# A change to a kernel

A Trainium2 kernel in raw Bass. Each change is traced through the code before it is run; then its result is given, and at the end why.

## The inputs

From the reference program:

~~~python
kernel_name = 'mk_gnn_preln_d4_gnn_r8_636a00'
~~~

The reference program's inputs, by name, type and shape:

~~~text
x: float32 [6250, 128]
src: int32 [106250]
dst: int32 [106250]
edge_attr3_4x1: float32 [106250, 4, 1]
edge_type_64: int32 [106250]
edge_weight1: float32 [106250, 1]
L0_gnn_W_self0: float32 [128, 128]
L0_gnn_W_neigh0: float32 [128, 128]
L0_gnn_b0: float32 [128]
L0_gnn_W_self1: float32 [128, 128]
L0_gnn_W_neigh1: float32 [128, 128]
L0_gnn_b1: float32 [128]
L0_gnn_W_self2: float32 [128, 128]
L0_gnn_W_neigh2: float32 [128, 128]
L0_gnn_b2: float32 [128]
L1_gnn_coeffs_t: float32 [3]
L1_gnn_lin_weight: float32 [3, 128, 128]
L1_gnn_lin_bias: float32 [3, 128]
L1_gnn_att_src: float32 [3, 1, 4, 32]
L1_gnn_att_dst: float32 [3, 1, 4, 32]
L3_gnn_weight: float32 [16, 128, 128]
L3_gnn_w_comp: float32 [64, 16]
L3_gnn_h_bias: float32 [128]
L3_gnn_loop_weight: float32 [128, 128]
~~~

## The kernel

This version passes the check below. Parts that the changes do not touch are left out, as marked.

~~~python
from contextlib import ExitStack
import concourse.bass as bass
from concourse import mybir
F32 = mybir.dt.float32
BF16 = mybir.dt.bfloat16
I32 = mybir.dt.int32
ALU = mybir.AluOpType
ACT = mybir.ActivationFunctionType
AX = mybir.AxisListType.X
P = 128
NODES = 6250
FEAT = 128
HEADS = 4
HC = FEAT // HEADS
EDGES = 106250
RELS = 64
BASES = 16
COEFS = 3
BLOCKS = -(-NODES // P)
LAST = NODES - (BLOCKS - 1) * P
ROWS = BLOCKS * P
EP = P
EC = -(-EDGES // EP)
CT = 10
CU = 6
CHUNKS = -(-EC // (CT * CU)) * CU
CI = CHUNKS // CU
CB = CT * BLOCKS
EW = CHUNKS * CT
SU = 10
SI = -(-EC // SU)
SPARE = EP * EC - EDGES
LIVE = EC - SPARE
PART_RUNS = [(0, 112), (112, P - 1)]
UNROLL = 16
HALF = UNROLL // 2
MAX_TILES = (EDGES + BLOCKS * P) // P
TILES = -(-MAX_TILES // UNROLL) * UNROLL
ITERS = TILES // UNROLL
RING = 4
W = 8
AUX = FEAT + HEADS
GB = 7
GI = BLOCKS // GB
BIG = float(2.0 ** 100)
TINY = float(2.0 ** -126)
LN_EPS = 1e-5
SLOPE = 0.2
assert 0 <= SPARE < EC and CI * CU * CT == EW and EC <= EW and GB * GI == BLOCKS
assert TILES % 8 == 0 and TILES // 8 <= P and CB <= 512
SUMS = ["sage0 F", "sage1 F", "sage2 F", "gat F",
        "rk0 F", "rk0 R", "rk1 F", "rk1 R", "rk2 F", "rk2 R", "rk3 F", "rk3 R", "rel F"]
SCALED = SUMS[3:]
ROWS_NAMED = ["sage0 F", "rk0 F", "rk0 R", "rel F"]
QUAD = 4
QUADS = TILES // QUAD
QRING = 4
WINDOW = 8
WINDOWS = TILES // WINDOW
SLOTS = 9
SLOT_BANKS = 3
PAD_BLOCKS = 44
assert TILES % PAD_BLOCKS == 0 and PAD_BLOCKS < BLOCKS
SUM_WORDS = (BLOCKS + SLOTS - 1) * AUX
WHOLE = [(0, BLOCKS)]
SEVENTHS = [(n * GB, (n + 1) * GB) for n in range(GI)]
THIRDS = [(0, 17), (17, 33), (33, BLOCKS)]
TABLES = {"sage0": WHOLE, "sage1": SEVENTHS, "sage2": SEVENTHS, "gat": SEVENTHS, "peak": WHOLE,
          "rk0": WHOLE, "rk1": THIRDS, "rk2": THIRDS, "rk3": THIRDS}
PAUSES = {"sage0 F": 5, "sage1 F": 4, "sage2 F": 14, "peak F": SI - 23}
def gnn_kernel(nc, x, src, dst, edge_attr, edge_type, edge_weight, W_self0, W_neigh0, b0, W_self1,
               W_neigh1, b1, W_self2, W_neigh2, b2, coeffs, lin_weight, lin_bias, att_src, att_dst,
               rel_weight, w_comp, h_bias, loop_weight, out):
    with ExitStack() as ctx:
        def sb(name, shape, dt=F32):
            return ctx.enter_context(nc.sbuf_tensor(name, shape, dt))
        def sem(name):
            return ctx.enter_context(nc.semaphore(name))
        def dram(name, shape, dt=F32):
            return nc.dram_tensor(name, shape, dt, kind="Internal").ap()
# ... lines 81 to 89 left out
        X = sb("X", [P, BLOCKS, FEAT])
        H = sb("H", [P, BLOCKS, FEAT])
        work = sb("work", [P, 2 * SUM_WORDS])
        K = work[:, 0:BLOCKS * FEAT].rearrange("p (b f) -> p b f", f=FEAT)
        sums_flat = {"R": work[:, 0:SUM_WORDS], "F": work[:, SUM_WORDS:]}
        SUM_OF = {key: flat.rearrange("p (b f) -> p b f", f=AUX)[:, 0:BLOCKS, :] for key, flat in sums_flat.items()}
        ACC, ACC_R = SUM_OF["F"], SUM_OF["R"]
        lists = {"F": sb("list_F", [P, TILES, W]), "R": sb("list_R", [P, TILES, W])}
        rows_of_list = {"F": sb("rows_F", [P, TILES], I32), "R": sb("rows_R", [P, TILES], I32)}
        slot_of = {"F": sb("slot_F", [1, TILES], I32), "R": sb("slot_R", [1, TILES], I32)}
        rows = sb("rows", [P, UNROLL, AUX])
        onehot = sb("onehot", [P, UNROLL, P])
        iota_i = sb("iota_i", [P, P], I32)
        part_i = sb("part_i", [P, 1], I32)
        iota = sb("iota", [P, P])
# ... lines 105 to 107 left out
        ident = sb("ident", [P, P])
# ... lines 109 to 119 left out
        PEAK = sb("PEAK", [P, BLOCKS, HEADS])
        ADM = sb("ADM", [P, BLOCKS, 2 * HEADS])
        REC = sb("REC", [P, BLOCKS, HEADS])
# ... lines 123 to 139 left out
        PARTS = 3
        NV = PARTS * 2 * HEADS
        groups_bf = hflat[:, 0:2 * RING * P].bitcast(BF16)
        onehot4 = groups_bf[:, 0:2 * RING * P].rearrange("p (s t e) -> p s t e", s=2, t=RING)
        member4 = groups_bf[:, 2 * RING * P:].rearrange("p (s t e) -> p s t e", s=2, t=RING)
        at = 2 * RING * P
        ADM_PARTS = hflat[:, at:at + BLOCKS * NV // 2].bitcast(BF16).rearrange("p (b k h) -> p b k h", b=BLOCKS, k=PARTS)
# ... lines 147 to 152 left out
        W_REL = work[:, 0:RELS * FEAT]
        W_MIX = work[:, 2048:2048 + RELS * FEAT]
        K_LAST = work[:, 8704:8704 + BLOCKS * FEAT].rearrange("p (b f) -> p b f", f=FEAT)
        SQ = 4 * 512
        stage = lists["R"][:, :, :].rearrange("p t w -> p (t w)")[:, 0:3 * SQ].rearrange("p (s n) -> p s n", s=3)
        bases_sb = work[0:BASES, 2048 + RELS * FEAT:2048 + RELS * FEAT + 4096].rearrange("b (i o) -> b i o", o=32)
        def place(at, n, dt=F32, p=EP):
            v = work[0:p, at:at + n]
            return v if dt == F32 else v.bitcast(dt)
# ... lines 162 to 171 left out
        earlier, ones, zeros = (work[:, at:at + n // 2].bitcast(BF16) for at, n in ((EW * 15, P), (EW * 15 + 64, P), (EW * 15 + 128, 512)))
# ... lines 173 to 175 left out
        member_bf = work[0:EP, 850:850 + CU * CB // 2].bitcast(BF16).rearrange("p (s n) -> p s n", s=CU)
        rank_t = work[0:EP, 2330:2330 + CB]
        carry = work[:, 2830:2830 + BLOCKS]
# ... lines 179 to 186 left out
        tile_slot_i = work[:, 11516:11524].bitcast(I32)
        tile_cmp = work[:, 11100:11100 + 8 * BLOCKS].rearrange("p (t b) -> p t b", b=BLOCKS)
        ps = ctx.enter_context(nc.psum_tensor("ps", [P, 8, 512], F32))
        half_of = [ps[:, SLOT_BANKS * n:SLOT_BANKS * (n + 1), :] for n in range(2)]
        raw_blank = sem("raw_blank")
        spare_ready = sem("spare_ready")
        raw_loaded = sem("raw_loaded")
# ... lines 194 to 215 left out
        sums_clear = sem("sums_clear")
# ... lines 217 to 221 left out
        quad_summed = sem("quad_summed")
        window_summed = sem("window_summed")
        window_stored = sem("window_stored")
# ... lines 225 to 230 left out
        share_members = sem("share_members")
        rows_turned = sem("rows_turned")
# ... lines 233 to 259 left out
        written = sem("written")
        def quads_before(name):
            return QUADS * SUMS.index(name)
        def windows_before(name):
            return WINDOWS * SUMS.index(name)
        def quad_of_rows(q):
            return rows[:, q % QRING * QUAD:(q % QRING + 1) * QUAD, :].rearrange("p t f -> p (t f)")
        def quad_there(name, q):
            return 16 * (1 if name == "gat F" else QUAD) * (q // QRING + 1)
        def table_at(eng, name):
            eng.wait_ge(table_written, 16 * parts_through(name))
        def parts_through(name):
            names = list(TABLES)
            return sum(len(TABLES[other]) for other in names[:names.index(name) + 1])
        def blocks_of_tiles(engine, t):
            _, values = nc.values_load_multi_w_load_instructions(
                block_of[0:1, t:t + UNROLL], engines=(engine,), min_val=0, max_val=BLOCKS - 1,
                skip_runtime_bounds_check_because="each is a count of BLOCKS - 1 comparisons")
            return values
        def blocks_of_body(engine, i):
            _, values = nc.values_load_multi_w_load_instructions(
                block_of[0:1, bass.ds(i * UNROLL, UNROLL)], engines=(engine,), min_val=0, max_val=BLOCKS - 1,
                skip_runtime_bounds_check_because="each is a count of BLOCKS - 1 comparisons")
            return values
        def firsts_of(engine, key, w, n):
            _, values = nc.values_load_multi_w_load_instructions(
                slot_of[key][0:1, w * WINDOW:(w + n) * WINDOW].rearrange("o (w j) -> o w j", j=WINDOW)[:, :, 0], engines=(engine,),
                min_val=0, max_val=(BLOCKS - 1) * AUX,
                skip_runtime_bounds_check_because="each is AUX times a count of BLOCKS - 1 comparisons")
            return values
        def slots_of(engine, key, w):
            _, values = nc.values_load_multi_w_load_instructions(
                slot_of[key][0:1, w * WINDOW + 1:(w + 1) * WINDOW], engines=(engine,),
                min_val=0, max_val=2 * 512 + AUX,
                skip_runtime_bounds_check_because="each block has a tile, so that eight tiles in a row are of eight blocks in a row at most")
            return values
# ... lines 296 to 318 left out
            def load_list(k, key):
                for q in range(SU):
                    sp.wait_ge(scattered[q], 16 * len(range(q, EC, SU)) * (k + 1))
                sp.dma_start(lists[key][:, :, :].rearrange("p t w -> p (t w)"),
                             list_dram[key][0:P * TILES, :].rearrange("(p t) w -> p (t w)", p=P)).then_inc(list_loaded, 16)
# ... lines 324 to 385 left out
            def scatter(key, c):
                pool.indirect_dma_start(out=list_dram[key], out_offset=bass.IndirectOffsetOnAxis(ap=to_row[key][:, c:c + 1], axis=0),
                                        in_=lists[key][0:EP, c, :], in_offset=None).then_inc(scattered[c % SU], 16)
# ... lines 389 to 395 left out
            def gathers(name, from_table):
                key, n0 = name[-1], quads_before(name)
                for q in range(QUADS):
                    if n0 + q >= QRING:
                        pool.wait_ge(quad_summed, n0 + q - QRING + 1)
                    for s in range(QUAD):
                        t = q * QUAD + s
                        pool.indirect_dma_start(out=rows[:, t % UNROLL, 0:FEAT], out_offset=None, in_=from_table,
                                                in_offset=bass.IndirectOffsetOnAxis(ap=rows_of_list[key][:, t:t + 1], axis=0)
                                                ).then_inc(quad_landed[name][q % QRING], 16)
            def peak_gathers():
                for q in range(QUADS):
                    if q >= QRING:
                        pool.wait_ge(spilled[q % QRING], 16 * (q // QRING))
                        pool.wait_ge(alphas_moved, q - QRING + 1)
                    for s in range(QUAD):
                        t = q * QUAD + s
                        pool.indirect_dma_start(out=rows[:, t % UNROLL, :], out_offset=None, in_=gat_table,
                                                in_offset=bass.IndirectOffsetOnAxis(ap=rows_of_list["F"][:, t:t + 1], axis=0)
                                                ).then_inc(peak_landed[q % QRING], 16)
# ... lines 416 to 438 left out
        def _(act):
# ... lines 440 to 447 left out
            for view, arr in loads:
                act.dma_start(view, arr).then_inc(weights_loaded, 16)
            act.sem_inc(shares_exp, 1)
            def store_window(key, w, m0, firsts):
                act.wait_ge(window_summed, m0 + w + 1)
                nc.scalar.copy(sums_flat[key][:, bass.ds(firsts[w % 10], SLOTS * AUX)].rearrange("p (k f) -> p k f", k=SLOT_BANKS),
                               half_of[w % 2][:, :, 0:SLOTS * AUX // SLOT_BANKS]).then_inc(window_stored, 1)
            def store_windows(name):
                key, m0 = name[-1], windows_before(name)
                for w in range(WINDOWS):
                    if w % 10 == 0:
                        firsts = firsts_of(mybir.EngineType.Activation, key, w, 10)
                    store_window(key, w, m0, firsts)
            def root_of(k):
                act.wait_ge(variance, k + 1)
                nc.scalar.sqrt(stat[:, 2, :], stat[:, 1, :]).then_inc(root, 1)
            def peak_pass():
                for q in range(QUADS):
                    act.wait_ge(alphas_moved, q + 1)
                    if q >= 2:
                        act.wait_ge(peak_summed, q - 1)
                    for t in range(q * QUAD, (q + 1) * QUAD):
                        for h in range(HEADS - 1):
                            ins = nc.scalar.mul(diag[:, t % (2 * QUAD), h, :], ident[:, :], share[:, t, h:h + 1])
                        ins.then_inc(diag_ready, 1)
            def share_and_sums():
                m0 = windows_before("gat F")
                for i in range(ITERS + 2):
                    for g in range(UNROLL // RING):
                        if i < ITERS:
                            act.wait_ge(rows_turned, i * (UNROLL // RING) + g + 3)
                            nc.scalar.copy(member4[:, g % 2, :, :].rearrange("p t e -> p (t e)"), ps[:, 7, :]).then_inc(turned_copied, 1)
                        if g == 0 and 1 <= i <= ITERS:
                            act.wait_ge(shares_raw, i)
                            nc.scalar.activation(share[:, (i - 1) * UNROLL:i * UNROLL, :], alpha16[:, 1, :, :], ACT.Exp).then_inc(shares_exp, 1)
                        if g % 2 and i >= 2:
                            w = (i - 2) * 2 + g // 2
                            if w % 10 == 0:
                                firsts = firsts_of(mybir.EngineType.Activation, "F", w, 10)
                            store_window("F", w, m0, firsts)
            def copy_turned(k):
                c = GI * k
                for g in range(GI):
                    act.wait_ge(dense_turned, c + g + 1)
                    if g >= 2:
                        act.wait_ge(dense_out, c + g - 1)
                    for n in range(2 if k < 3 else 1):
                        ins = nc.scalar.copy(turned[g % 2][n][:, :, :].rearrange("p g f -> p (g f)"),
                                             ps[:, 2 * n:2 * n + 2, :].rearrange("p k f -> p (k f)")[:, 0:GB * P])
                    ins.then_inc(dense_copied, 1)
# ... lines 498 to 506 left out
            share_and_sums()
            root_of(2)
            for k in range(4):
                for key in "FR":
                    store_windows(f"rk{k} {key}")
            root_of(3)
            for g in range(GI):
                act.wait_ge(dense_turned, GI * 4 + g + 1)
                nc.scalar.copy(H[:, g * GB:(g + 1) * GB, :].rearrange("p g f -> p (g f)"),
                               ps[:, g % 4 * 2:g % 4 * 2 + 2, :].rearrange("p k f -> p (k f)")[:, 0:GB * P]).then_inc(dense_copied, 1)
            store_windows("rel F")
        class Steps:
            def __init__(self, dve):
                self.dve, self.n, self.reg, self.per = dve, 0, None, 0
            def __call__(self, ins, wait=True):
                self.n += 1
                ins.then_inc(step, 1)
                if wait:
                    self.dve.wait_ge(step, self.n if self.reg is None else self.reg * self.per + (self.n - self.skipped))
            def enter(self, reg, per, start=0):
                self.reg, self.per, self.n0, self.skipped = reg, per, self.n, per * start
            def leave(self, trips):
                assert self.n - self.n0 == self.per, (self.n - self.n0, self.per)
                self.n = self.n0 + self.per * trips
                self.reg = None
        @block.vector
        def _(dve):
            v = nc.vector
            def move(into, of):
                return v.tensor_scalar(into, of, 1.0, None, ALU.mult)
            st = Steps(dve)
# ... lines 538 to 541 left out
            dve.wait_ge(iotas, 5)
            st(v.tensor_copy(iota[:, :], iota_i[:, :]), False)
            st(v.tensor_copy(iota_bf[:, :], iota_i[:, :]), False)
            st(v.tensor_copy(part[:, :], part_i[:, :]), False)
            st(v.tensor_copy(tile_no, tile_no_i))
            v.tensor_scalar(ident[:, :], iota[:, :], part[:, 0:1], None, ALU.is_equal).then_inc(consts, 1)
            v.tensor_scalar(earlier[:, :], iota[:, :], part[:, 0:1], None, ALU.is_gt).then_inc(consts, 1)
            v.memset(ones[:, :], 1.0).then_inc(consts, 1)
            v.memset(zeros[:, :], 0.0).then_inc(consts, 1)
# ... lines 551 to 555 left out
                st(v.tensor_copy(lists[key][:, :, 0], rows_of_list["F"][:, :]), False)
                if key == "F":
                    st(v.tensor_scalar(lists[key][:, :, 1], rows_of_list["F"][:, :], float(RELS), None, ALU.mult), False)
# ... lines 559 to 563 left out
            def blocks_of_nodes(key, near):
                st(v.tensor_scalar(key_t, near, 7, None, ALU.arith_shift_right))
                st(v.tensor_copy(hi_f[key], key_t))
# ... lines 567 to 581 left out
            def members(key, i, t, m0):
                dve.wait_ge(chunk_summed, i * CU + (m0 + t + 1))
                hi = hi_f[key][:, bass.ds(i * CU * CT + t * CT, CT)].unsqueeze(2).to_broadcast([EP, CT, BLOCKS])
                v.tensor_tensor(member_bf[:, t, :].rearrange("p (c b) -> p c b", b=BLOCKS), hi,
                                iota[0:EP, 0:BLOCKS].unsqueeze(1).to_broadcast([EP, CT, BLOCKS]),
                                ALU.is_equal).then_inc(chunk_members, 1)
            blocks_of_nodes("F", dst_i)
            for k, key in enumerate("FR"):
# ... lines 590 to 625 left out
                with dve.Fori(0, CI) as i:
# ... lines 627 to 629 left out
                    for t in range(CU):
                        dve.wait_ge(chunk_summed, i * CU + (m0 + t + 1 + CU))
                        rank3 = rank_t.rearrange("p (c b) -> p c b", b=BLOCKS)
                        st(v.tensor_tensor(rank3, ps[0:EP, t % 3, 0:CB].rearrange("p (c b) -> p c b", b=BLOCKS),
                                           carry[0:EP, :].unsqueeze(1).to_broadcast([EP, CT, BLOCKS]), ALU.add))
                        st(v.tensor_tensor(rank_t, rank_t, member_bf[:, t, :], ALU.mult))
                        st(v.tensor_reduce(pos_f[:, t * CT:(t + 1) * CT], rank3, AX, ALU.add), False)
                        v.tensor_tensor(carry, carry, ps[:, 3 + t % 3, 0:BLOCKS], ALU.add).then_inc(chunk_ranked, 1)
                        dve.wait_ge(chunk_ranked, i * CU + (k * CHUNKS + t + 1 + 2))
                    st(v.tensor_copy(key_n, pos_f))
# ... lines 640 to 660 left out
            def name_rows(key, word):
                if word == 1:
                    v.tensor_copy(rows_of_list[key][:, :], lists[key][:, :, 1]).then_inc(rows_named, 1)
                else:
                    v.tensor_copy(rows_of_list[key][:, :], lists[key][:, :, 0]).then_inc(rows_named, 1)
            def wide(a):
                return a.unsqueeze(2).to_broadcast([P, BLOCKS, FEAT])
            def heads(a):
                return a.rearrange("p b (h c) -> p (b h) c", c=HC)
            def over_heads(a):
                return a.rearrange("p b h -> p (b h)").unsqueeze(2).to_broadcast([P, BLOCKS * HEADS, HC])
            def norm_relu(k, K=K, parts=()):
# ... lines 673 to 680 left out
                for lo, hi in parts:
                    v.scalar_tensor_tensor(out=H[:, lo:hi, :], in0=H[:, lo:hi, :], scalar=0.0,
                                           in1=stat[:, 3, lo:hi].unsqueeze(2).to_broadcast([P, hi - lo, FEAT]), op0=ALU.max, op1=ALU.mult).then_inc(dense_in, 1)
                if parts:
                    return None
                return v.scalar_tensor_tensor(out=H[:, :, :], in0=H[:, :, :], scalar=0.0, in1=wide(stat[:, 3, :]), op0=ALU.max, op1=ALU.mult)
            def members_of_window(name, w):
                m0, L = windows_before(name), lists[name[-1]]
                if m0 + w >= 2:
                    dve.wait_ge(window_stored, m0 + w - 1)
                for q in (2 * w, 2 * w + 1):
                    slots = slice(q % QRING * QUAD, (q % QRING + 1) * QUAD)
                    v.tensor_tensor(onehot[:, slots, :], iota[:, :].unsqueeze(1).to_broadcast([P, QUAD, P]),
                                    L[:, q * QUAD:(q + 1) * QUAD, 2].unsqueeze(2).to_broadcast([P, QUAD, P]),
                                    ALU.is_equal).then_inc(quad_members, 1)
            def scale_quad(name, q, weights, aux):
                slots, tiles = slice(q % QRING * QUAD, (q % QRING + 1) * QUAD), slice(q * QUAD, (q + 1) * QUAD)
                dve.wait_ge(quad_landed[name][q % QRING], quad_there(name, q))
                if aux is not None:
                    st(move(rows[:, slots, FEAT:AUX], aux[:, tiles, :]), False)
                at = rows[:, slots, 0:FEAT]
                if weights is None:
                    v.tensor_tensor(at, at, lists[name[-1]][:, tiles, 7].unsqueeze(2).to_broadcast([P, QUAD, FEAT]), ALU.mult).then_inc(quad_scaled, 1)
                else:
                    at = at.rearrange("p t (h c) -> p t h c", c=HC)
                    v.tensor_tensor(at, at, weights[:, tiles, :].unsqueeze(3).to_broadcast([P, QUAD, HEADS, HC]), ALU.mult).then_inc(quad_scaled, 1)
            def sums_begin(name):
                v.memset(SUM_OF[name[-1]][:, 0, :], 0.0).then_inc(sums_clear, 1)
                members_of_window(name, 0)
            def sums_end(name):
                dve.wait_ge(window_stored, windows_before(name) + WINDOWS)
            def block_sums(name, weights=None, aux=None):
                sums_begin(name)
                for w in range(WINDOWS):
                    if name in SCALED:
                        scale_quad(name, 2 * w, weights, aux)
                    if w + 1 < WINDOWS:
                        members_of_window(name, w + 1)
                    if name in SCALED:
                        scale_quad(name, 2 * w + 1, weights, aux)
                sums_end(name)
            def dense(k):
                pair, c = k < 3, GI * k
                def mean_of(g):
                    blocks = slice(g * GB, (g + 1) * GB)
                    if g >= 2:
                        dve.wait_ge(dense_turned, c + g - 1)
                    v.tensor_tensor(means[g % 2][:, :, :], ACC[:, blocks, 0:FEAT],
                                    rdeg[:, blocks].unsqueeze(2).to_broadcast([P, GB, FEAT]), ALU.mult).then_inc(dense_in, 1)
                if pair:
                    mean_of(0)
                    mean_of(1)
                else:
                    dve.sem_inc(dense_in, GI)
                for g in range(GI):
                    dve.wait_ge(dense_out, c + g + 1)
                    hv, bank = H[:, g * GB:(g + 1) * GB, :], 4 + g % 2 * 2
                    done = v.tensor_tensor(hv, ps[:, bank:bank + 2, :].rearrange("p k f -> p (k f)")[:, 0:GB * P].rearrange("p (g f) -> p g f", f=FEAT),
                                           bias[:, k, :].unsqueeze(1).to_broadcast([P, GB, FEAT]), ALU.add)
                    done.then_inc(dense_read, 1)
                    if pair and g + 2 < GI:
                        mean_of(g + 2)
                    if k != 2:
                        dve.wait_ge(dense_read, c + g + 1)
                    if k < 2:
                        v.tensor_scalar(hv, hv, 0.0, None, ALU.max).then_inc(table_ready, 1)
                    elif not pair:
                        dve.sem_inc(table_ready, 1)
                dve.wait_ge(dense_read, c + GI)
            dve.wait_ge(x_loaded, 32)
            dve.wait_ge(blocks_written, 48)
            norm_relu(0, ACC[:, :, 0:FEAT]).then_inc(table_ready, 1)
            for g in range(FEAT // 8):
                dve.wait_ge(rel_mixed, g + 1)
                v.tensor_copy(W_MIX.rearrange("p (r o) -> p o r", o=FEAT)[:, g * 8:(g + 1) * 8, :],
                              ps[:, 6 + g % 2, :].rearrange("p (o r) -> p o r", r=RELS)).then_inc(rel_copied, 1)
            dve.wait_ge(list_loaded, 16)
            st(v.tensor_copy(rows_of_list["F"][:, :], lists["F"][:, :, 1]))
            v.tensor_scalar(rows_of_list["F"][:, :], rows_of_list["F"][:, :], 6, None, ALU.arith_shift_right).then_inc(rows_named, 1)
            st(v.memset(rows[:, :, FEAT:], 1.0), False)
            dve.wait_ge(rel_kept, 16)
            for k in range(3):
                block_sums(f"sage{k} F")
                if k == 0:
                    st(v.tensor_scalar(rdeg[:, :], ACC[:, :, FEAT], 1.0, None, ALU.max))
# ... lines 766 to 776 left out
            st(v.memset(ADM[:, :, HEADS:], -BIG))
            v.tensor_scalar(never, ident[:, :], -BIG, None, ALU.mult).then_inc(peak_consts, 1)
            dve.wait_ge(blocks_loaded, 48)
            def peak_largest(q, j, blk):
                dve.wait_ge(peak_read, q + 1)
                if q or j:
                    dve.wait_ge(peak_added, q * QUAD + j)
                at = ADM[:, bass.ds(blk, 1), HEADS:].rearrange("p b h -> p (b h)")
                v.tensor_tensor(at, at, peak4[:, q % 2, j * HEADS:(j + 1) * HEADS], ALU.max).then_inc(peak_added, 1)
            def peak_operands(q, between):
                slots, tiles = slice(q % 2 * QUAD, (q % 2 + 1) * QUAD), slice(q * QUAD, (q + 1) * QUAD)
                node = lists["F"][:, tiles, 2].unsqueeze(2).to_broadcast([P, QUAD, P])
# ... lines 789 to 799 left out
            def peaks_of(q):
                dve.wait_ge(peak_summed, q + 1)
                v.tensor_reduce(peak4[:, q % 2, :], ps[:, q % 2 * QUAD:(q % 2 + 1) * QUAD, :].rearrange("p k (h e) -> p (k h) e", h=HEADS),
                                AX, ALU.max).then_inc(peak_read, 1)
# ... lines 804 to 806 left out
                def between(j):
                    if q >= 2:
                        peak_largest(q - 2, j, blk[(q - 2) % QRING * QUAD + j])
# ... lines 810 to 819 left out
            table_at(dve, "peak")
            st(v.tensor_tensor(PEAK[:, :, :], ADM[:, :, HEADS:], ADM[:, :, 0:HEADS], ALU.add))
            st(v.scalar_tensor_tensor(out=ADM[:, :, HEADS:], in0=PEAK[:, :, :], scalar=SLOPE, in1=PEAK[:, :, :], op0=ALU.mult, op1=ALU.max))
            st(v.tensor_copy(ident_bf, ident[:, :]), False)
            st(v.tensor_copy(ADM_PARTS[:, :, 0, :], ADM[:, :, :]))
            st(v.tensor_tensor(adm_rest, ADM[:, :, :], ADM_PARTS[:, :, 0, :], ALU.subtract))
            st(v.tensor_copy(ADM_PARTS[:, :, 1, :], adm_rest))
            st(v.tensor_tensor(adm_rest, adm_rest, ADM_PARTS[:, :, 1, :], ALU.subtract))
            st(v.tensor_copy(ADM_PARTS[:, :, 2, :], adm_rest))
            def members_of(i, g):
                dve.wait_ge(rows_turned, i * (UNROLL // RING) + g + 1)
                v.tensor_tensor(onehot4[:, g % 2, :, :], iota[:, :].unsqueeze(1).to_broadcast([P, RING, P]),
                                lists["F"][:, i * UNROLL + g * RING:i * UNROLL + (g + 1) * RING, 2].unsqueeze(2).to_broadcast([P, RING, P]),
                                ALU.is_equal).then_inc(share_members, 1)
            def exponents(i):
                dve.wait_ge(fetched, i + 1)
                v.tensor_copy(parts16.rearrange("p t k h -> p (t k h)"), ps[:, 6, 0:UNROLL * NV]).then_inc(fetch_read, 1)
                dve.wait_ge(fetch_read, i + 2)
                st(v.tensor_tensor(adm16, parts16[:, :, 2, :], parts16[:, :, 1, :], ALU.add))
                st(v.tensor_tensor(adm16, adm16, parts16[:, :, 0, :], ALU.add))
                dve.wait_ge(shares_exp, i + 1)
                st(v.tensor_tensor(alpha16[:, 0, :, :], share[:, i * UNROLL:(i + 1) * UNROLL, :], adm16[:, :, 0:HEADS], ALU.add))
                st(v.scalar_tensor_tensor(out=alpha16[:, 1, :, :], in0=alpha16[:, 0, :, :], scalar=SLOPE, in1=alpha16[:, 0, :, :], op0=ALU.mult, op1=ALU.max))
                st(v.tensor_tensor(alpha16[:, 1, :, :], alpha16[:, 1, :, :], adm16[:, :, HEADS:], ALU.subtract))
                v.tensor_scalar(alpha16[:, 1, :, :], alpha16[:, 1, :, :], 0.0, None, ALU.min).then_inc(shares_raw, 1)
# ... lines 845 to 867 left out
            v.tensor_scalar(H[:, BLOCKS - 1, :], H[:, BLOCKS - 1, :], valid[:, 0:1], None, ALU.mult).then_inc(table_ready, 1)
            dve.wait_ge(table_ready, parts_through("rk0"))
            st(v.tensor_tensor(X[:, :, :], X[:, :, :], H[:, :, :], ALU.add))
            for k in range(4):
                if k:
                    table_at(dve, f"rk{k}")
                for key in "FR":
                    if k == 0 and key == "R":
                        dve.wait_ge(list_loaded, 32)
                        name_rows("R", 0)
                    attr = lists[key][:, :, 3:3 + HEADS]
                    block_sums(f"rk{k} {key}", weights=attr, aux=attr if k == 0 else None)
                n = AUX if k == 0 else FEAT
                for lo, hi in THIRDS:
                    A, count = ACC[:, lo:hi, 0:FEAT], hi - lo
                    st(v.tensor_tensor(ACC[:, lo:hi, 0:n], ACC[:, lo:hi, 0:n], ACC_R[:, lo:hi, 0:n], ALU.add))
                    if k == 0:
                        st(v.tensor_scalar(REC[:, lo:hi, :], ACC[:, lo:hi, FEAT:AUX], TINY, None, ALU.max))
                        st(v.reciprocal(REC[:, lo:hi, :], REC[:, lo:hi, :]))
# ... lines 887 to 890 left out
                    if k < 3:
                        v.tensor_tensor(A, A, H[:, lo:hi, :], ALU.add).then_inc(table_ready, 1)
                    else:
                        st(v.tensor_tensor(X[:, lo:hi, :], X[:, lo:hi, :], A, ALU.add))
# ... lines 895 to 900 left out
            for u in range(4):
                dve.wait_ge(rel_product, u + 1)
                if u == 3:
                    dve.wait_ge(rel_written[0], 16)
                v.tensor_copy(stage[:, u % 3, :], ps[:, 4 * (u % 2):4 * (u % 2) + 4, :].rearrange("p k f -> p (k f)")).then_inc(rel_staged, 1)
            def three_blocks(i, last):
                for n in range(12):
                    dve.wait_ge(rel_product, i * 12 + (5 + n))
                    dve.wait_ge(rel_written[(n + 1) % 3], i * 64 + 16 * ((4 + n) // 3))
                    v.tensor_copy(stage[:, (n + 1) % 3, :], ps[:, 4 * (n % 2):4 * (n % 2) + 4, :].rearrange("p k f -> p (k f)")).then_inc(rel_staged, 1)
                    if n % 4 == 3 and not last:
                        move(held[:, n // 4, :], H[:, bass.ds(i * 3 + (4 + n // 4), 1), :].rearrange("p b f -> p (b f)")).then_inc(block_held, 1)
            with dve.Fori(0, (BLOCKS - 1) // 3 - 1) as i:
                three_blocks(i, False)
            three_blocks((BLOCKS - 1) // 3 - 1, True)
            dve.wait_ge(rel_staged, 4 * BLOCKS)
            for g in range(GI):
                dve.wait_ge(dense_out, GI * 4 + g + 1)
                bank = g % 4 * 2
                v.tensor_tensor(H[:, g * GB:(g + 1) * GB, :], ps[:, bank:bank + 2, :].rearrange("p k f -> p (k f)")[:, 0:GB * P].rearrange("p (g f) -> p g f", f=FEAT),
                                bias[:, 4, :].unsqueeze(1).to_broadcast([P, GB, FEAT]), ALU.add).then_inc(loop_added, 1)
            dve.wait_ge(loop_added, GI)
            block_sums("rel F")
            for lo, hi in THIRDS:
                A, xv = ACC[:, lo:hi, 0:FEAT], X[:, lo:hi, :]
                st(v.tensor_tensor(A, A, H[:, lo:hi, :], ALU.add))
                v.scalar_tensor_tensor(out=xv, in0=A, scalar=0.0, in1=xv, op0=ALU.max, op1=ALU.add).then_inc(result_ready, 1)
        @block.tensor
        def _(pe):
# ... lines 930 to 933 left out
            for k in range(2):
                mm(ps[:, 6, 0:CB], ones[0:EP, :], zeros[0:EP, 0:CB], start=True, stop=False)
                with pe.Fori(0, CI) as i:
                    for t in range(CU):
                        pe.wait_ge(chunk_members, i * CU + (2 * k * CHUNKS + t + 1))
                        mm(ps[:, 6, 0:CB], ones[0:EP, :], member_bf[:, t, :], start=False, stop=False, skip_group_check=True).then_inc(chunk_summed, 1)
                mm(ps[:, 6, 0:CB], ones[0:EP, :], zeros[0:EP, 0:CB], start=False, stop=True).then_inc(counts_closed, 1)
                with pe.Fori(0, CI) as i:
                    for t in range(CU):
# ... lines 943 to 955 left out
            pe.wait_ge(gat_mixed, 4)
            tr(ps[:, 7, 0:FEAT], mean[:, 0, :], ident[:, :]).then_inc(gat_turned, 1)
            for g in range(FEAT // 8):
                pe.wait_ge(bases_loaded, 16 * (g // 4 + 1))
# ... lines 960 to 964 left out
            def sum_quad(name, w, second, width, offsets):
                key, n0, m0 = name[-1], quads_before(name), windows_before(name)
                half = half_of[w % 2].rearrange("p k f -> p (k f)")
                if not second:
                    if w % 2 == 0:
                        offsets["firsts"] = firsts_of(mybir.EngineType.PE, key, w, 2)
                    offsets["slots"] = slots_of(mybir.EngineType.PE, key, w)
                    cleared = SLOTS * AUX // SLOT_BANKS
# ... lines 973 to 976 left out
                if name in SCALED:
                    pe.wait_ge(quad_scaled, n0 - quads_before(SCALED[0]) + q + 1)
                else:
                    pe.wait_ge(quad_members, n0 + q + 1)
                    pe.wait_ge(quad_landed[name][q % QRING], quad_there(name, q))
                for j in range(second * QUAD, (second + 1) * QUAD):
                    s = (w * WINDOW + j) % UNROLL
                    into = half[:, 0:width] if j == 0 else half[:, bass.ds(offsets["slots"][j - 1], width)]
                    ins = mm(into, onehot[:, s, :], rows[:, s, 0:width], start=False, stop=True, skip_group_check=True)
                ins.then_inc(quad_summed, 1)
                if second:
                    if m0 + w:
                        pe.wait_ge(window_stored, m0 + w)
                    mm(half[:, 0:width], ident[:, :], sums_flat[key][:, bass.ds(offsets["firsts"][w % 2], width)],
                       start=False, stop=True, skip_group_check=True).then_inc(window_summed, 1)
            def block_sums(name, width=FEAT):
                offsets = {}
                pe.wait_ge(sums_clear, SUMS.index(name) + 1)
                for w in range(WINDOWS):
                    for second in range(2):
                        sum_quad(name, w, second, width, offsets)
            def turn(dst_bank, of, j):
                return tr(ps[:, dst_bank + j // 4, (j % 4) * P:(j % 4 + 1) * P], of, ident[:, :])
            def dense(k):
                pair, c = k < 3, GI * k
                for g in range(GI + 1):
                    if g < GI:
                        pe.wait_ge(dense_in, c + g + 1)
                        if g >= 1:
                            pe.wait_ge(dense_copied, c + g)
                        for j in range(GB):
                            ins = turn(0, H[:, g * GB + j, :], j)
                            if pair:
                                ins = turn(2, means[g % 2][:, j, :], j)
                        ins.then_inc(dense_turned, 1)
                    if g >= 1:
                        m = g - 1
                        pe.wait_ge(dense_copied, c + m + 1)
                        if m >= 2:
                            pe.wait_ge(dense_read, c + m - 1)
                        for j in range(GB):
                            o = ps[:, 4 + m % 2 * 2 + j // 4, (j % 4) * P:(j % 4 + 1) * P]
                            ins = mm(o, turned[m % 2][0][:, j, :], w_pair[:, 2 * k, :] if pair else w_gat[:, :], start=True, stop=not pair)
                            if pair:
                                ins = mm(o, turned[m % 2][1][:, j, :], w_pair[:, 2 * k + 1, :], start=False, stop=True)
                        ins.then_inc(dense_out, 1)
# ... lines 1023 to 1077 left out
            def product(n, slot):
                q = n % 4
                for c in range(4):
                    ins = mm(ps[:, 4 * (n % 2) + c, :], held[:, slot, :],
                             W_REL[:, (4 * q + c) * 512:(4 * q + c + 1) * 512], start=True, stop=True)
                ins.then_inc(rel_product, 1)
# ... lines 1084 to 1103 left out
_INS = ["x", "src", "dst", "edge_attr3_4x1", "edge_type_64", "edge_weight1", "L0_gnn_W_self0", "L0_gnn_W_neigh0", "L0_gnn_b0",
# ... lines 1105 to 1107 left out
def kernel(**inputs):
# ... lines 1109 to 1114 left out
    for name in _INS:
        a = _np.ascontiguousarray(inputs[name])
        arrays[f"in_{name}_dram"] = a
        args.append(nc.dram_tensor(f"in_{name}_dram", a.shape, _mybir.dt.from_np(a.dtype), kind="ExternalInput").ap())
    args.append(nc.dram_tensor("out_0_dram", (NODES, FEAT), _mybir.dt.float32, kind="ExternalOutput").ap())
# ... lines 1120 to 1123 left out
~~~

## The check

Each version is built for the chip and then run in the instruction-level simulator with its race detector on. The run must end, and the outputs must be finite and agree with the reference within bounds. A version can fail by a data race, a semaphore race, a deadlock, NaN or inf, wrong values, a read of memory that it has not written, or a refusal by the build. The simulator fills memory that was never written with NaN and refuses most reads of bytes that still belong to an earlier tile. The race detector takes semaphore waits and drains, with what follows from them, as order. Queue order serves between TensorE's matmuls and transposes, except in the row-tile case below; on another engine it does not order a compute instruction's write after an earlier compute instruction's read, whatever the distance. It also counts as data races, when nothing orders them, two engines on one PSUM bank and 32-partition quadrant, reads included; two matmuls from different row tiles of one tiling mode into one bank and quadrant; and two Pool instructions in which different Q7 cores both read or both write the same 16 partitions, the cores being counted from each operand's start partition. A wait on an engine's compute instruction covers its earlier compute instructions. Most reads of SBUF or PSUM bytes last written under another tensor's name are refused, padding included.

## Change 1, to the kernel above

~~~diff
--- before.py
+++ after.py
@@ -91,9 +91,8 @@
         H = sb("H", [P, BLOCKS, FEAT])
         work = sb("work", [P, 2 * SUM_WORDS])
         K = work[:, 0:BLOCKS * FEAT].rearrange("p (b f) -> p b f", f=FEAT)
-        sums_flat = {"R": work[:, 0:SUM_WORDS], "F": work[:, SUM_WORDS:]}
-        SUM_OF = {key: flat.rearrange("p (b f) -> p b f", f=AUX)[:, 0:BLOCKS, :] for key, flat in sums_flat.items()}
-        ACC, ACC_R = SUM_OF["F"], SUM_OF["R"]
+        sums_flat = work[:, SUM_WORDS:]
+        ACC = sums_flat.rearrange("p (b f) -> p b f", f=AUX)[:, 0:BLOCKS, :]
         lists = {"F": sb("list_F", [P, TILES, W]), "R": sb("list_R", [P, TILES, W])}
         rows_of_list = {"F": sb("rows_F", [P, TILES], I32), "R": sb("rows_R", [P, TILES], I32)}
         slot_of = {"F": sb("slot_F", [1, TILES], I32), "R": sb("slot_R", [1, TILES], I32)}
@@ -187,6 +186,8 @@
         tile_slot_i = work[:, 11516:11524].bitcast(I32)
         tile_cmp = work[:, 11100:11100 + 8 * BLOCKS].rearrange("p (t b) -> p t b", b=BLOCKS)
         ps = ctx.enter_context(nc.psum_tensor("ps", [P, 8, 512], F32))
+        numbers_of = {"gat F": ps[:, 6, 512 - P:512]}
+        numbers_ps = ps[:, 7, 512 - P:512]
         half_of = [ps[:, SLOT_BANKS * n:SLOT_BANKS * (n + 1), :] for n in range(2)]
         raw_blank = sem("raw_blank")
         spare_ready = sem("spare_ready")
@@ -262,6 +263,10 @@
             return QUADS * SUMS.index(name)
         def windows_before(name):
             return WINDOWS * SUMS.index(name)
+        def adds(name):
+            return name.endswith(" R")
+        def products_before(name):
+            return WINDOWS * len([other for other in SUMS[:SUMS.index(name)] if not adds(other)])
         def quad_of_rows(q):
             return rows[:, q % QRING * QUAD:(q % QRING + 1) * QUAD, :].rearrange("p t f -> p (t f)")
         def quad_there(name, q):
@@ -448,16 +453,16 @@
             for view, arr in loads:
                 act.dma_start(view, arr).then_inc(weights_loaded, 16)
             act.sem_inc(shares_exp, 1)
-            def store_window(key, w, m0, firsts):
+            def store_window(w, m0, firsts):
                 act.wait_ge(window_summed, m0 + w + 1)
-                nc.scalar.copy(sums_flat[key][:, bass.ds(firsts[w % 10], SLOTS * AUX)].rearrange("p (k f) -> p k f", k=SLOT_BANKS),
+                nc.scalar.copy(sums_flat[:, bass.ds(firsts[w % 10], SLOTS * AUX)].rearrange("p (k f) -> p k f", k=SLOT_BANKS),
                                half_of[w % 2][:, :, 0:SLOTS * AUX // SLOT_BANKS]).then_inc(window_stored, 1)
             def store_windows(name):
-                key, m0 = name[-1], windows_before(name)
+                key, m0 = name[-1], products_before(name)
                 for w in range(WINDOWS):
                     if w % 10 == 0:
                         firsts = firsts_of(mybir.EngineType.Activation, key, w, 10)
-                    store_window(key, w, m0, firsts)
+                    store_window(w, m0, firsts)
             def root_of(k):
                 act.wait_ge(variance, k + 1)
                 nc.scalar.sqrt(stat[:, 2, :], stat[:, 1, :]).then_inc(root, 1)
@@ -471,7 +476,7 @@
                             ins = nc.scalar.mul(diag[:, t % (2 * QUAD), h, :], ident[:, :], share[:, t, h:h + 1])
                         ins.then_inc(diag_ready, 1)
             def share_and_sums():
-                m0 = windows_before("gat F")
+                m0 = products_before("gat F")
                 for i in range(ITERS + 2):
                     for g in range(UNROLL // RING):
                         if i < ITERS:
@@ -484,7 +489,7 @@
                             w = (i - 2) * 2 + g // 2
                             if w % 10 == 0:
                                 firsts = firsts_of(mybir.EngineType.Activation, "F", w, 10)
-                            store_window("F", w, m0, firsts)
+                            store_window(w, m0, firsts)
             def copy_turned(k):
                 c = GI * k
                 for g in range(GI):
@@ -507,8 +512,7 @@
             share_and_sums()
             root_of(2)
             for k in range(4):
-                for key in "FR":
-                    store_windows(f"rk{k} {key}")
+                store_windows(f"rk{k} F")
             root_of(3)
             for g in range(GI):
                 act.wait_ge(dense_turned, GI * 4 + g + 1)
@@ -542,6 +546,7 @@
             dve.wait_ge(iotas, 5)
             st(v.tensor_copy(iota[:, :], iota_i[:, :]), False)
             st(v.tensor_copy(iota_bf[:, :], iota_i[:, :]), False)
+            st(v.tensor_copy(numbers_ps, iota_i[:, :]), False)
             st(v.tensor_copy(part[:, :], part_i[:, :]), False)
             st(v.tensor_copy(tile_no, tile_no_i))
             v.tensor_scalar(ident[:, :], iota[:, :], part[:, 0:1], None, ALU.is_equal).then_inc(consts, 1)
@@ -583,7 +588,7 @@
                 dve.wait_ge(chunk_summed, i * CU + (m0 + t + 1))
                 hi = hi_f[key][:, bass.ds(i * CU * CT + t * CT, CT)].unsqueeze(2).to_broadcast([EP, CT, BLOCKS])
                 v.tensor_tensor(member_bf[:, t, :].rearrange("p (c b) -> p c b", b=BLOCKS), hi,
-                                iota[0:EP, 0:BLOCKS].unsqueeze(1).to_broadcast([EP, CT, BLOCKS]),
+                                numbers_ps[0:EP, 0:BLOCKS].unsqueeze(1).to_broadcast([EP, CT, BLOCKS]),
                                 ALU.is_equal).then_inc(chunk_members, 1)
             blocks_of_nodes("F", dst_i)
             for k, key in enumerate("FR"):
@@ -630,9 +635,10 @@
                     for t in range(CU):
                         dve.wait_ge(chunk_summed, i * CU + (m0 + t + 1 + CU))
                         rank3 = rank_t.rearrange("p (c b) -> p c b", b=BLOCKS)
-                        st(v.tensor_tensor(rank3, ps[0:EP, t % 3, 0:CB].rearrange("p (c b) -> p c b", b=BLOCKS),
-                                           carry[0:EP, :].unsqueeze(1).to_broadcast([EP, CT, BLOCKS]), ALU.add))
-                        st(v.tensor_tensor(rank_t, rank_t, member_bf[:, t, :], ALU.mult))
+                        ahead = ps[0:EP, t % 3, 0:CB]
+                        ahead3 = ahead.rearrange("p (c b) -> p c b", b=BLOCKS)
+                        st(v.tensor_tensor(ahead3, ahead3, carry[0:EP, :].unsqueeze(1).to_broadcast([EP, CT, BLOCKS]), ALU.add))
+                        st(v.tensor_tensor(rank_t, ahead, member_bf[:, t, :], ALU.mult))
                         st(v.tensor_reduce(pos_f[:, t * CT:(t + 1) * CT], rank3, AX, ALU.add), False)
                         v.tensor_tensor(carry, carry, ps[:, 3 + t % 3, 0:BLOCKS], ALU.add).then_inc(chunk_ranked, 1)
                         dve.wait_ge(chunk_ranked, i * CU + (k * CHUNKS + t + 1 + 2))
@@ -686,11 +692,12 @@
                 return v.scalar_tensor_tensor(out=H[:, :, :], in0=H[:, :, :], scalar=0.0, in1=wide(stat[:, 3, :]), op0=ALU.max, op1=ALU.mult)
             def members_of_window(name, w):
                 m0, L = windows_before(name), lists[name[-1]]
+                numbers = numbers_of.get(name, numbers_ps)
                 if m0 + w >= 2:
                     dve.wait_ge(window_stored, m0 + w - 1)
                 for q in (2 * w, 2 * w + 1):
                     slots = slice(q % QRING * QUAD, (q % QRING + 1) * QUAD)
-                    v.tensor_tensor(onehot[:, slots, :], iota[:, :].unsqueeze(1).to_broadcast([P, QUAD, P]),
+                    v.tensor_tensor(onehot[:, slots, :], numbers.unsqueeze(1).to_broadcast([P, QUAD, P]),
                                     L[:, q * QUAD:(q + 1) * QUAD, 2].unsqueeze(2).to_broadcast([P, QUAD, P]),
                                     ALU.is_equal).then_inc(quad_members, 1)
             def scale_quad(name, q, weights, aux):
@@ -705,19 +712,34 @@
                     at = at.rearrange("p t (h c) -> p t h c", c=HC)
                     v.tensor_tensor(at, at, weights[:, tiles, :].unsqueeze(3).to_broadcast([P, QUAD, HEADS, HC]), ALU.mult).then_inc(quad_scaled, 1)
             def sums_begin(name):
-                v.memset(SUM_OF[name[-1]][:, 0, :], 0.0).then_inc(sums_clear, 1)
+                if adds(name):
+                    dve.sem_inc(sums_clear, 1)
+                else:
+                    v.memset(ACC[:, 0, :], 0.0).then_inc(sums_clear, 1)
                 members_of_window(name, 0)
+            def add_window(name, w, firsts):
+                dve.wait_ge(quad_summed, quads_before(name) + 2 * w + 2)
+                if windows_before(name) + w:
+                    dve.wait_ge(window_stored, windows_before(name) + w)
+                into = sums_flat[:, bass.ds(firsts[w % 10], SLOTS * AUX)].rearrange("p (k f) -> p k f", k=SLOT_BANKS)
+                v.tensor_tensor(into, half_of[w % 2][:, :, 0:SLOTS * AUX // SLOT_BANKS], into, ALU.add).then_inc(window_stored, 1)
             def sums_end(name):
                 dve.wait_ge(window_stored, windows_before(name) + WINDOWS)
             def block_sums(name, weights=None, aux=None):
                 sums_begin(name)
                 for w in range(WINDOWS):
+                    if adds(name) and w % 10 == 1:
+                        firsts = firsts_of(mybir.EngineType.DVE, name[-1], w - 1, 10)
                     if name in SCALED:
                         scale_quad(name, 2 * w, weights, aux)
+                    if adds(name) and w:
+                        add_window(name, w - 1, firsts)
                     if w + 1 < WINDOWS:
                         members_of_window(name, w + 1)
                     if name in SCALED:
                         scale_quad(name, 2 * w + 1, weights, aux)
+                if adds(name):
+                    add_window(name, WINDOWS - 1, firsts)
                 sums_end(name)
             def dense(k):
                 pair, c = k < 3, GI * k
@@ -759,6 +781,7 @@
             v.tensor_scalar(rows_of_list["F"][:, :], rows_of_list["F"][:, :], 6, None, ALU.arith_shift_right).then_inc(rows_named, 1)
             st(v.memset(rows[:, :, FEAT:], 1.0), False)
             dve.wait_ge(rel_kept, 16)
+            st(v.tensor_copy(numbers_ps, iota[:, :]))
             for k in range(3):
                 block_sums(f"sage{k} F")
                 if k == 0:
@@ -820,6 +843,7 @@
             table_at(dve, "peak")
             st(v.tensor_tensor(PEAK[:, :, :], ADM[:, :, HEADS:], ADM[:, :, 0:HEADS], ALU.add))
             st(v.scalar_tensor_tensor(out=ADM[:, :, HEADS:], in0=PEAK[:, :, :], scalar=SLOPE, in1=PEAK[:, :, :], op0=ALU.mult, op1=ALU.max))
+            st(v.tensor_copy(numbers_of["gat F"], iota[:, :]), False)
             st(v.tensor_copy(ident_bf, ident[:, :]), False)
             st(v.tensor_copy(ADM_PARTS[:, :, 0, :], ADM[:, :, :]))
             st(v.tensor_tensor(adm_rest, ADM[:, :, :], ADM_PARTS[:, :, 0, :], ALU.subtract))
@@ -828,7 +852,7 @@
             st(v.tensor_copy(ADM_PARTS[:, :, 2, :], adm_rest))
             def members_of(i, g):
                 dve.wait_ge(rows_turned, i * (UNROLL // RING) + g + 1)
-                v.tensor_tensor(onehot4[:, g % 2, :, :], iota[:, :].unsqueeze(1).to_broadcast([P, RING, P]),
+                v.tensor_tensor(onehot4[:, g % 2, :, :], numbers_of["gat F"].unsqueeze(1).to_broadcast([P, RING, P]),
                                 lists["F"][:, i * UNROLL + g * RING:i * UNROLL + (g + 1) * RING, 2].unsqueeze(2).to_broadcast([P, RING, P]),
                                 ALU.is_equal).then_inc(share_members, 1)
             def exponents(i):
@@ -868,6 +892,8 @@
             v.tensor_scalar(H[:, BLOCKS - 1, :], H[:, BLOCKS - 1, :], valid[:, 0:1], None, ALU.mult).then_inc(table_ready, 1)
             dve.wait_ge(table_ready, parts_through("rk0"))
             st(v.tensor_tensor(X[:, :, :], X[:, :, :], H[:, :, :], ALU.add))
+            st(v.memset(sums_flat[:, BLOCKS * AUX:], 0.0))
+            st(v.tensor_copy(numbers_ps, iota[:, :]))
             for k in range(4):
                 if k:
                     table_at(dve, f"rk{k}")
@@ -877,10 +903,8 @@
                         name_rows("R", 0)
                     attr = lists[key][:, :, 3:3 + HEADS]
                     block_sums(f"rk{k} {key}", weights=attr, aux=attr if k == 0 else None)
-                n = AUX if k == 0 else FEAT
                 for lo, hi in THIRDS:
                     A, count = ACC[:, lo:hi, 0:FEAT], hi - lo
-                    st(v.tensor_tensor(ACC[:, lo:hi, 0:n], ACC[:, lo:hi, 0:n], ACC_R[:, lo:hi, 0:n], ALU.add))
                     if k == 0:
                         st(v.tensor_scalar(REC[:, lo:hi, :], ACC[:, lo:hi, FEAT:AUX], TINY, None, ALU.max))
                         st(v.reciprocal(REC[:, lo:hi, :], REC[:, lo:hi, :]))
@@ -920,6 +944,7 @@
                 v.tensor_tensor(H[:, g * GB:(g + 1) * GB, :], ps[:, bank:bank + 2, :].rearrange("p k f -> p (k f)")[:, 0:GB * P].rearrange("p (g f) -> p g f", f=FEAT),
                                 bias[:, 4, :].unsqueeze(1).to_broadcast([P, GB, FEAT]), ALU.add).then_inc(loop_added, 1)
             dve.wait_ge(loop_added, GI)
+            st(v.tensor_copy(numbers_ps, iota[:, :]))
             block_sums("rel F")
             for lo, hi in THIRDS:
                 A, xv = ACC[:, lo:hi, 0:FEAT], X[:, lo:hi, :]
@@ -966,7 +991,9 @@
                 key, n0, m0 = name[-1], quads_before(name), windows_before(name)
                 half = half_of[w % 2].rearrange("p k f -> p (k f)")
                 if not second:
-                    if w % 2 == 0:
+                    if adds(name):
+                        pe.wait_ge(window_stored, m0 + w - 1)
+                    elif w % 2 == 0:
                         offsets["firsts"] = firsts_of(mybir.EngineType.PE, key, w, 2)
                     offsets["slots"] = slots_of(mybir.EngineType.PE, key, w)
                     cleared = SLOTS * AUX // SLOT_BANKS
@@ -984,10 +1011,10 @@
                     into = half[:, 0:width] if j == 0 else half[:, bass.ds(offsets["slots"][j - 1], width)]
                     ins = mm(into, onehot[:, s, :], rows[:, s, 0:width], start=False, stop=True, skip_group_check=True)
                 ins.then_inc(quad_summed, 1)
-                if second:
+                if second and not adds(name):
                     if m0 + w:
                         pe.wait_ge(window_stored, m0 + w)
-                    mm(half[:, 0:width], ident[:, :], sums_flat[key][:, bass.ds(offsets["firsts"][w % 2], width)],
+                    mm(half[:, 0:width], ident[:, :], sums_flat[:, bass.ds(offsets["firsts"][w % 2], width)],
                        start=False, stop=True, skip_group_check=True).then_inc(window_summed, 1)
             def block_sums(name, width=FEAT):
                 offsets = {}
~~~

### Trace

1. The hunks, in order.
- `sums_flat` becomes the upper half of `work`; `ACC_R` goes.
- New PSUM views: `numbers_of["gat F"]` = bank 6, columns 384..511; `numbers_ps` = bank 7, columns 384..511.
- `adds`, `products_before`: counts without the " R" sums.
- ScalarE stores wait on `window_summed` by `products_before`; R stores go.
- DVE copies `iota_i` into `numbers_ps`; `members` reads it.
- The rank add is done in place in `ps[0:EP, t % 3, 0:CB]`.
- `members_of_window` reads PSUM numbers; `sums_begin` uses `sem_inc` for R; `add_window` is new and increments `window_stored`.
- `numbers_ps` is refilled before sage0, rk0 and rel F; bank 6 is filled before the share pass; `members_of` reads it.
- A memset of the `sums_flat` tail is added; the `ACC_R` add goes.
- PE: for R, a wait on `window_stored` and no carry matmul.

2. Operand legality. Each changed `tensor_tensor` has one PSUM tensor input. `members`, `members_of` and `members_of_window` pair numbers with an SBUF list, the rank ops pair `ahead` with `carry` or `member_bf`, and `add_window` pairs `half_of` with `into`. The Trainium skill, "PSUM — Partial Sum Buffer", limits VectorE to one PSUM tensor input and to 4-byte writes into PSUM; `ps` is F32. Shapes in `add_window`: 9·132 = 1188 = 3·396 on both sides.

3. Counts. EC = 831, CHUNKS = 84, TILES = 880 (879 rounded up), QUADS = 220, WINDOWS = 110, ITERS = 55. `window_summed` now rises only for F sums: `products_before("rk1 F")` = 5·110 = 550, which matches PE's increments. `window_stored` still rises 110 per sum, ScalarE for F and DVE for R, so `windows_before` holds. `firsts` on DVE loads at w = 1, 11, ..., 101 for windows 0..9, ..., 100..109, so the last `add_window(109)` uses `firsts[9]`, the right one.

4. Is `window_stored` ambiguous with two incrementing engines? DVE's R increments follow `sums_end("rk0 F")`, which waits for 550, all of ScalarE's. ScalarE's next increment waits on `window_summed` ≥ 551. PE gives that after `sums_clear` ≥ 7, which DVE increments after `sums_end("rk0 R")` at 660. The values are totally ordered.

5. R pass, m0 = 550. PE window w waits for `window_stored` ≥ 549 + w, which is add w−2, the last reader of `half_of[w % 2]`. DVE at loop w runs scale 2w, add w−1, members w+1 (waits 550 + w, which is add w−1), scale 2w+1. Add w−1 needs quads up to 2w−1, scaled in loop w−1, so no cycle forms. `onehot` slots of window w+1 were read by window w−1, which add w−1 waited for. Consecutive adds overlap in `sums_flat` and are chained by `window_stored` ≥ m0 + w. The furthest write ends at 48·132 + 1188 = 7524 words, and SUM_WORDS = 57·132 = 7524. The tail from word 6468 is memset under `st` before rk0 F.

6. Binning phase. `members` reads bank 7, which DVE wrote; the waited `st` on `tile_no` covers that write. PE's printed binning matmuls use bank 6, and DVE's printed rank ops and `carry` add read banks 0..5. The in-place add follows `chunk_summed`, and `chunk_ranked` comes from a later DVE instruction, so a wait on it covers the add. PE's second loop body is left out. `tr(ps[:, 7, 0:FEAT], ...)` sits after both loops behind `gat_mixed`, whose increments are not printed; this stays unsettled.

7. Does `numbers_ps` survive `dense`? PE's outputs go to bank `4 + m % 2 * 2 + j // 4`, columns `(j % 4) * P`. For odd m, j = 4..6 lands in bank 7, columns 0..383, so columns 384..511 keep their data. Is the bank shared in time? `members_of_window("sage1 F", 0)` follows `dve.wait_ge(dense_read, c + GI)`, and those reads waited on `dense_out`. The next dense on PE waits on `dense_in`, incremented after the last members read. Both directions are ordered. The refill before sage0 follows the copies that waited on every `rel_mixed`. The refill before rel F follows `loop_added`.

8. Share pass, where bank 6 has two users. `members_of(i, g)` now reads `ps[:, 6, 384:512]` on all 128 partitions, after only `dve.wait_ge(rows_turned, i * 4 + g + 1)`. `exponents(i)` reads `ps[:, 6, 0:UNROLL * NV]`, with NV = 3·2·4 = 24, so 16·24 = 384 columns, after `fetched` ≥ i + 1. Those columns are the fetch of `ADM_PARTS` through `member4`, matmul outputs from PE. The bytes are disjoint, but the check counts two engines on one bank and quadrant. The same skill page states that different addresses in one bank and quadrant still collide.

9. What orders those two accesses? With N = 4i + g: DVE members N increments `share_members`. PE turns `onehot4` into bank 7 and increments `rows_turned`. ScalarE waits for `rows_turned` ≥ N + 3 and copies bank 7 into `member4[:, g % 2]`, incrementing `turned_copied`. ScalarE's wait for turn N is N + 3, so the semaphore starts at 2, and DVE's wait N + 1 means turn N−2 is done. Fetch M needs `member4` from copy M, so it comes after turn M.
- Members N waits only for turn N−2. Fetch N−2 cannot have come before that turn, so this wait does not cover it.
- Fetch N−2 follows copy N−2, turn N−2 and members N−2. It follows members N only if a wait that PE passes before issuing it covers members N, as one on `share_members` N does.
- Bank 7 is single, so turn N must wait for copy N−1. `member4` has two slots, so copy N overwrites what fetch N−2 reads. ScalarE's only printed wait is on turn N, so fetch N−2 precedes turn N in PE's queue.

10. Real numbers. If PE issues turn 1 then fetch 0: fetch 0 follows members 1, while members 2 is released by turn 0 and is ordered with fetch 0 by nothing. If PE issues fetch 0 before turn 1: members 1 and 2 are both free beside it. A third order is possible: PE waits on `share_members` N, then issues fetch N−2, then turn N. Members N+1 is released by turn N−1, which comes earlier than fetch N−2, so it is unordered with that fetch. Every order leaves an unordered pair. PE's share-pass lines and DVE's driver loop are left out. The printed `members_of` has one wait, and `exponents` waits on `fetched` once per four groups, for trip i only. Middle trips, such as N = 110, and the late groups repeat the pattern. In the passing version `members_of` touched no PSUM, so no wait against the fetches was needed there.

11. `members_of_window("gat F", w)` also reads bank 6, with waits on `window_stored` only. ScalarE stores window (i−2)·2 + g//2 inside trip i, so these reads interleave with fetches two trips ahead, a second exposure to the same conflict. Moving numbers to bank 6 avoids ScalarE's and PE's use of bank 7 but meets the fetch writes.

12. Weighing. Legality, counts, the R pass and the dense banks close. The `gat_mixed` transpose is unsettled and would be the same kind of fault. The DVE read of bank 6 beside PE's fetch matmuls has no ordering wait in the printed lines under any PE order. The forecast is a PSUM bank conflict on bank 6 early in the share pass, before any wrong value could be compared.

Verdict before the run: it fails with a data race (chance of passing: 12 in 100).

### Result

The version failed with a data race.

~~~text
PsumBankConflict: PSUM bank conflict (core 0): PE WRITE(ps) and the earlier DVE READ(ps) both use PSUM bank 6, partitions 0-31, and nothing orders them: the earlier instruction is DVE instruction #4003 and engine PE is only synchronized with DVE instructions through #4001.
Prior Instruction I-72611 : DVE TensorTensor wait:S[rows_turned]>=3 out=[dt.bfloat16@H_set:[[12544, 128], [1, 512]]] in=[dt.float32@ps_set+3456:[[4096, 128], [0, 4], [1, 128]], dt.float32@list_F_set+66:[[7040, 128], [8, 4], [0, 128]]] op=AluOpType.is_equal  update:S[share_members]++1
Current Instruction I-117153 :  PE Matmult out=[dt.float32@ps_set+3072:[[4096, 128], [1, 24]]] in=[dt.bfloat16@H_set:R[PE_tmp_117151][[12544, 128], [1, 24]], dt.bfloat16@H_set+1024:[[12544, 128], [1, 128]]] start_tensor_calc=True stop_tensor_calc=True tile_size=(128, 128) tile_position=(0, 0) 
~~~

## Trying a fix

Steps 8 to 11 hold the fault. DVE's `rows_turned` >= 3 and list offset 66 mean members 2, #4003; PE's 24 columns at 3072 start bank 6, synchronized through #4001. Banks 0 to 7 are all taken, so both "gat F" readers need numbers from SBUF's `iota`.

~~~diff
--- before.py
+++ after.py
@@ -187,5 +187,5 @@
         tile_cmp = work[:, 11100:11100 + 8 * BLOCKS].rearrange("p (t b) -> p t b", b=BLOCKS)
         ps = ctx.enter_context(nc.psum_tensor("ps", [P, 8, 512], F32))
-        numbers_of = {"gat F": ps[:, 6, 512 - P:512]}
+        numbers_of = {"gat F": iota[:, :]}
         numbers_ps = ps[:, 7, 512 - P:512]
         half_of = [ps[:, SLOT_BANKS * n:SLOT_BANKS * (n + 1), :] for n in range(2)]
@@ -844,5 +844,4 @@
             st(v.tensor_tensor(PEAK[:, :, :], ADM[:, :, HEADS:], ADM[:, :, 0:HEADS], ALU.add))
             st(v.scalar_tensor_tensor(out=ADM[:, :, HEADS:], in0=PEAK[:, :, :], scalar=SLOPE, in1=PEAK[:, :, :], op0=ALU.mult, op1=ALU.max))
-            st(v.tensor_copy(numbers_of["gat F"], iota[:, :]), False)
             st(v.tensor_copy(ident_bf, ident[:, :]), False)
             st(v.tensor_copy(ADM_PARTS[:, :, 0, :], ADM[:, :, :]))
~~~

Both `members_of` and `members_of_window("gat F", w)` leave bank 6 and read `iota`, as in the passing version; dropping the copy avoids a self-write and lies outside any counted loop. No wait or count changes. The remaining risk is what the stopped run never reached: the `rk` adds on DVE, the handover of `window_stored`, and the refills of bank 7. Their printed waits close, so passing is more likely than not. Chance of passing: 80 in 100.

The patched version passed the check.

The pass confirms that moving both "gat F" readers to `iota` cures the fault, though not on a chip. "both "gat F" readers need" is too strong: added waits could also order them. "No wait or count changes" is false: the dropped `st` lowers `step` and its later waits by one. "the refills of bank 7" includes the one before sage0, already reached. The patch gives up PSUM numbers for "gat F".

## Why change 1 failed

The deciding rule is the check's: two engines on one PSUM bank and quadrant need an order, reads included and disjoint columns no excuse. The Trainium skill, "PSUM — Partial Sum Buffer", agrees.

Before the change `members_of` read `iota` in SBUF, so bank 6 had no such reader.

A chip would be harmed when the two overlap: that page reports an error status and mostly wrong reads.

The trace in hindsight. Steps 8 to 10 decided it. One clause of step 9 is too strong: ScalarE's loop also prints a wait on `shares_raw` and, in `store_window`, one on `window_summed`. From trip 1 on, the `shares_raw` wait comes before the copy of group 1, so the order of fetch and turn is not forced there. Neither wait stands before copy 2, so the pair of the message is untouched.

Step 9's start value of 2 for `rows_turned` and step 10's three PE orders were inferred, because PE's share-pass lines are left out. Step 10's "Every order leaves an unordered pair" holds for those three only. If PE waited on `share_members` for members N+1, then issued fetch N−2 and then turn N, members N+2 would wait for turn N, and every `members_of` read would be ordered with that fetch. Step 11's interleaving also rested on left-out lines. That second exposure is not reported, and the patched version lacks it, reading `iota` for "gat F"; alone it is not run.

Step 6's doubt about the transpose behind `gat_mixed` is settled for the check: the patched version keeps `numbers_ps` in bank 7 and passes, with the R pass and the in-place rank add in it.

To carry over. When a VectorE operand moves from SBUF into spare columns of a PSUM bank, list every other engine's accesses to the same bank and quadrant and find the wait, or the chain of waits, that orders each read against them. Disjoint columns in one bank and quadrant do not separate the accesses.
